# A change to a kernel

A Trainium2 kernel in Tile. Each change is traced through the code before it is run; then its result is given, and at the end why.

## The inputs

From the reference program:

~~~python
kernel_name = 'mk_decoder_preln_d2_seqx_r4_4db693'
~~~

The reference program's inputs, by name, type and shape:

~~~text
x: float32 [8, 256, 256]
ctx_2048: float32 [8, 256, 512]
itok_Bx1_68_817: int32 [8, 1]
L0_attn_Wq: float32 [256, 256]
L0_attn_bq: float32 [256]
L0_attn_Wk: float32 [256, 256]
L0_attn_bk: float32 [256]
L0_attn_Wv: float32 [256, 256]
L0_attn_bv: float32 [256]
L0_attn_Wo: float32 [256, 256]
L0_attn_bo: float32 [256]
L0_xattn_b: float32 [256]
L0_ffn_gate_w: float32 [256, 8]
L0_ffn_experts: float32 [8, 256, 256]
L1_attn_Wq: float32 [256, 256]
L1_attn_Wk: float32 [256, 256]
L1_attn_Wv: float32 [256, 256]
L1_attn_Wo: float32 [256, 256]
L1_xattn_Wq: float32 [256, 1024]
L1_xattn_Wkv: float32 [512, 2048]
L1_xattn_null_kv: float32 [2, 64]
L1_xattn_Wout: float32 [1024, 256]
L1_xattn_ln_scale: float32 [256]
L1_xattn_ln_bias: float32 [256]
L1_ffn_router_DE: float32 [256, 8]
L1_ffn_w1_eDF: float32 [8, 256, 704]
L1_ffn_w3_eDF: float32 [8, 256, 704]
L1_ffn_w2_eFD: float32 [8, 704, 256]
L1_ffn_ws1_DF: float32 [256, 704]
L1_ffn_ws3_DF: float32 [256, 704]
L1_ffn_ws2_FD: float32 [704, 256]
~~~

## The kernel

This version passes the check below. Parts that the changes do not touch are left out, as marked.

~~~python
import math
from contextlib import ExitStack
import numpy as np
import concourse.bass as bass
import concourse.tile as tile
from concourse import mybir
from concourse._compat import with_exitstack
from concourse.masks import make_identity
F32 = mybir.dt.float32
BF16 = mybir.dt.bfloat16
I32 = mybir.dt.int32
U32 = mybir.dt.uint32
# ... lines 13 to 17 left out
P = 128
B, S, D = 8, 256, 256
NT = B * S // P
H, HD = 16, 16
HP = 32
CTX = 512
XH, XD = 16, 64
E = 8
TOP = S // E
# ... lines 27 to 56 left out
def beyond(ctx: ExitStack, tc: tile.TileContext, out: bass.AP, pos_i, exp_i, xs, packs, yo, stored):
    nc = tc.nc
    one = ctx.enter_context(tc.tile_pool(name="o1", bufs=1))
    work = ctx.enter_context(tc.tile_pool(name="o2", bufs=2))
    mm = ctx.enter_context(tc.tile_pool(name="omm", bufs=2, space=PSUM))
    ident = one.tile([P, P], F32, name="ident")
    make_identity(nc, ident)
    full, tail = FF // P, FF % P
    for t in range(COMMON, TILES):
        xr = work.tile([P, D], F32, tag="xr", name="xr")
        nc.sync.dma_start(xr, xs[bass.ts(t, P), :])
        ps = mm.tile([P, 2, P], F32, tag="tr", name="tr")
        for c in range(2):
            nc.tensor.transpose(ps[:, c, :], xr[:, bass.ts(c, P)], ident)
        xrT = work.tile([P, 2, P], F32, tag="xrT", name="xrT")
        nc.scalar.copy(xrT, ps)
# ... lines 73 to 75 left out
        for g in range(2):
# ... lines 77 to 94 left out
            for i in range(NFC):
                nc.tensor.matmul(
                    y[half], mid[:, i, half], w2[:, i, :], start=i == 0, stop=i == NFC - 1, skip_group_check=True
                )
        yr = work.tile([P, D], F32, tag="yr", name="yr")
        nc.scalar.copy(yr, y)
# ... lines 101 to 124 left out
):
    nc = tc.nc
    const = ctx.enter_context(tc.tile_pool(name="const", bufs=1))
# ... lines 128 to 146 left out
    bs = wa.tile([P, 3, D], F32, name="bias")
# ... lines 148 to 161 left out
    ident = const.tile([P, P], F32, name="ident")
    make_identity(nc, ident)
# ... lines 164 to 170 left out
    nc.vector.tensor_reduce(
        mask4, ident.rearrange("p (g m d) -> p m g d", g=2, m=4), AX.XY, ALU.add
    )
    dens = const.tile([P, 3, NT, H], F32, name="dens")
# ... lines 175 to 199 left out
    def layernorm_T(b, work, mm):
# ... lines 201 to 203 left out
            last = normed(xn[:, t, :], x[:, 2 * b + t, :], mv, rs, t)
        return last, transposed(xn, work, mm, "xnT")
    def product(out, lhsT, rhs, start, stop):
        for h in (slice(0, 64), slice(64, P)):
            nc.tensor.matmul(out[h], lhsT[:, h], rhs, start=start, stop=stop, skip_group_check=True)
    def transposed(rows, work, mm, tag, dst=None):
        ps = mm.tile([P, 2, 2 * P], F32, tag="mm", name="tr")
        for t in range(2):
            for c in range(2):
                nc.tensor.transpose(ps[:, c, t * P : (t + 1) * P], rows[:, t, c * P : (c + 1) * P], ident)
        if dst is None:
            dst = work.tile([P, 2, 2 * P], F32, tag=tag, name=tag)
# ... lines 216 to 231 stand in the diff
            if m % 2:
                nc.scalar.activation(qm[:, m], ps, AF.Copy, scale=masks[:, m : m + 1])
# ... lines 234 to 240 stand in the diff
            for kt in range(2):
                q0 = P if causal and kt else 0
                n = S - q0
                st = scp.tile([P, 2, 2, S], F32, tag="sc", name="st")
                for i in range(2):
                    for g in range(2):
                        rows = slice(64 * g, 64 * g + 64)
                        nc.tensor.matmul(
                            st[:, g, i, :n],
                            kT[rows, c, bass.ts(kt, P)],
                            qm[rows, 2 * mq + i, c, q0:],
                            start=True,
                            stop=True,
                        )
                pT = work.tile([P, 2, 2, S], F32, tag="pT", name="pT", bufs=4)
                kb = {} if bias is None else {"bias": bias[:, kt : kt + 1]}
                nc.scalar.activation(pT[:, :, :, :n], st[:, :, :, :n], AF.Exp, scale=scale, **kb)
                if causal:
                    nc.gpsimd.affine_select(
                        out=pT[:, :, :, :P],
                        in_=pT[:, :, :, :P],
                        compare_op=ALU.is_ge,
                        fill=0.0,
                        base=0,
                        pattern=[[0, 2], [0, 2], [1, P]],
                        channel_multiplier=-1,
# ... lines 267 to 317 stand in the diff
            qc,
            qk.rearrange("p (h d) -> p h d", d=HD),
            cos[:, t, :].unsqueeze(1).to_broadcast([P, 2 * H, HD]),
            ALU.mult,
        )
        qs = work.tile([P, 2 * H, HD], F32, tag="qs", name="qs")
        if layer == 0:
            of = "p (h i s) -> p s h i"
            src, dst = qk.rearrange(of, s=2, i=HD // 2), qs.rearrange("p h (i s) -> p s h i", s=2)
            sn = sin0[:, t, :].rearrange("p (i s) -> p s i", s=2)
        else:
            of = "p (h s i) -> p s h i"
            src, dst = qk.rearrange(of, s=2, i=HD // 2), qs.rearrange("p h (s i) -> p s h i", s=2)
            sn = sin1[:, t, :].rearrange("p (s i) -> p s i", s=2)
        for s in range(2):
            nc.vector.tensor_tensor(
                dst[:, s],
                src[:, 1 - s],
                sn[:, s, :].unsqueeze(1).to_broadcast([P, 2 * H, HD // 2]),
                ALU.mult,
# ... lines 338 to 344 stand in the diff
            if self.layer == 0 and self.b > 1:
                load_x(self.b)
            if self.layer == 1:
                pack(self.b)
        def prepare(self):
            self.head, xnT = layernorm_T(self.b, work, mm)
            yield
            qkr = work.tile([P, 2, 2 * D], F32, tag="qkr", name="qkr")
            for t in range(2):
                cols = bass.ts(t, P)
                def projected(ps, lo, hi):
                    for c in range(2):
                        product(ps, xnT[:, c, cols], self.w[:, c, lo:hi], c == 0, c == 1)
                qk = mm.tile([P, 2 * D], F32, tag="mm", name="qk")
                projected(qk, 0, 2 * D)
                qc, qs = rotary(qk, t, self.layer, work)
                if self.bias is not None:
                    nc.gpsimd.tensor_tensor(qc, qc, self.bias[0][:, t, :], ALU.add)
                (nc.vector if t else nc.gpsimd).tensor_tensor(qkr[:, t, :], qc, qs, ALU.add)
                v = mm.tile([P, 2 * D], F32, tag="mm", name="v")
                projected(v[:, :D], 2 * D, 3 * D)
                put_values(nc.scalar.copy, self.v_pad, t, v[:, :D])
                yield
            self.kT = transposed(qkr[:, :, D:], work, mm, "kT")
            qps = mm.tile([P, 2, S], F32, tag="mm", name="qps")
            for t in range(2):
                for c in range(2):
                    nc.tensor.transpose(qps[:, c, bass.ts(t, P)], qkr[:, t, bass.ts(c, P)], ident)
# ... lines 373 to 385 stand in the diff
                if self.bias is not None:
                    nc.gpsimd.tensor_tensor(xt, xt, self.bias[1], ALU.add)
                ps = mm.tile([P, 2 * D], F32, tag="mm", name="ao")[:, :D]
                for c in range(2):
                    product(ps, attT[:, c, bass.ts(t, P)], self.wo[:, c, :], c == 0, c == 1)
                nc.vector.tensor_tensor(xt, xt, ps, ALU.add)
            yield
    kbias = const.tile([P, B, 2], F32, name="kbias")
    mask4a = const.tile([P, B, 4], F32, name="mask4a")
    tokid = const.tile([P, 2], F32, name="tokid")
    def key_tables():
        tok_i = const.tile([P, 2], I32, name="tok_i")
# ... lines 398 to 403 left out
        for t in range(2):
            hid = small.tile([P, B], F32, tag="hid", name="hid")
            nc.vector.tensor_scalar(hid, seq, tokid[:, t : t + 1], -1.0e12, ALU.is_le, ALU.mult)
            nc.vector.scalar_tensor_tensor(kbias[:, :, t], hid, keyb[:, t : t + 1], alive, ALU.add, ALU.mult)
        nc.vector.tensor_tensor(
            mask4a,
            mask4.unsqueeze(1).to_broadcast([P, B, 4]),
            alive.unsqueeze(2).to_broadcast([P, B, 4]),
            ALU.mult,
        )
    class CrossAttention:
        pieces = 1, 1
        def __init__(self, b, v_pad):
            self.b, self.v_pad = b, v_pad
        def load(self):
            self.kT = work.tile([P, 2, S], F32, tag="memk", name="memk")
            nc.sync.dma_start(self.kT, a["ctx_T"][self.b, :D].rearrange("(c p) t -> p c t", p=P))
            self.mem = work.tile([P, 2, D], F32, tag="memv", name="memv")
            nc.sync.dma_start(self.mem, a["ctx_2048"][self.b, :, D:].rearrange("(t p) f -> p t f", p=P))
        def prepare(self):
            b = self.b
            for t in range(2):
                put_values(nc.gpsimd.tensor_copy, self.v_pad, t, self.mem[:, t, :])
            xn = work.tile([P, 2, D], F32, tag="xn", name="xnx")
            mv, rs = norm_stats([x[:, 2 * b + t, :] for t in range(2)], 1e-5, small, "ln")
            qps = mm.tile([P, 2, S], F32, tag="mm", name="qpsx")
            for t in range(2):
                normed(xn[:, t, :], x[:, 2 * b + t, :], mv, rs, t)
                for c in range(2):
                    nc.tensor.transpose(qps[:, c, bass.ts(t, P)], xn[:, t, bass.ts(c, P)], ident)
# ... lines 434 to 446 stand in the diff
    padv = [padded_values(pads, f"padv{i}", engine) for i, engine in enumerate((nc.vector, nc.gpsimd))]
    work = first.enter_context(tc.tile_pool(name="aw", bufs=2))
    banks = ExitStack()
    mm = banks.enter_context(tc.tile_pool(name="amm", bufs=3, space=PSUM))
    scp = banks.enter_context(tc.tile_pool(name="asc", bufs=2, space=PSUM))
    op = banks.enter_context(tc.tile_pool(name="ao", bufs=1, space=PSUM))
    turned = pads.tile([P, 2, 2 * D], F32, name="turned")
    offset = pads.tile([P, D], F32, name="offset")
    def turn():
        for t in range(2):
            qc, qs = rotary(bs[:, :2, :].rearrange("p i d -> p (i d)"), t, 0, work)
            nc.vector.tensor_tensor(turned[:, t, :], qc, qs, ALU.add)
    def add_up():
        ps = mm.tile([P, 2 * D], F32, tag="mm", name="ps")[:, :D]
        bvw = work.tile([P, 2, P], F32, tag="qc", name="bvw")
        nc.vector.tensor_copy(bvw, bv.unsqueeze(2).to_broadcast([P, 2, P]))
# ... lines 463 to 472 left out
    def expert_tables():
# ... lines 474 to 477 left out
        nc.gpsimd.dma_start(xs.rearrange("(s p) d -> p s d", p=P), zero.unsqueeze(1).to_broadcast([P, TILES, D]))
        nc.gpsimd.dma_start(
            ye[COMMON * P :].rearrange("(s p) d -> p s d", p=P), zero.unsqueeze(1).to_broadcast([P, TILES - COMMON, D])
        )
        nc.gpsimd.dma_start(yo.rearrange("(s p) d -> p s d", p=P), zero.unsqueeze(1).to_broadcast([P, TILES - COMMON + 1, D]))
# ... lines 483 to 488 left out
        kps = mm.tile([P, 2, 2 * P], F32, tag="mm", name="kps")
        keycol = one.tile([P, 2], F32, name="keycol")
        for h in range(2):
            nc.tensor.transpose(kps[:, h, :P], key[:, bass.ts(h, P)], ident)
# ... lines 493 to 498 left out
    def chosen_experts(b0, nb):
        xn = bwork.tile([P, 2 * nb, D], F32, tag="xnb", name="xnb")
        g = bwork.tile([P, nb, 2, E], F32, tag="g", name="g")
        for b in range(nb):
# ... lines 503 to 505 left out
            xnT = transposed(xn[:, 2 * b : 2 * b + 2, :], work, mm, "xnT")
            yield
            lg = mm.tile([P, 2, D], F32, tag="mm", name="lg")
            for t in range(2):
                for c in range(2):
                    product(lg[:, t, :E], xnT[:, c, bass.ts(t, P)], gate[:, c, :], c == 0, c == 1)
            nc.vector.tensor_scalar(g[:, b], lg[:, :, :E], 1e-6, None, ALU.max)
            yield
        gt = bwork.tile([P, 2, nb, E], F32, tag="gt", name="gt")
        for it in range(8):
            cs = mm.tile([P, nb, E], F32, tag="mm", name="cs")
# ... lines 517 to 519 left out
            nc.vector.reciprocal(rc, cs)
            nc.vector.tensor_tensor(g, g, rc.unsqueeze(2).to_broadcast([P, nb, 2, E]), ALU.mult)
# ... lines 522 to 524 left out
            nc.vector.reciprocal(rr, rsum)
            dst = gt.rearrange("p t b e -> p b t e") if it == 7 else g
            nc.vector.tensor_tensor(dst, g, rr.unsqueeze(3).to_broadcast([P, nb, 2, E]), ALU.mult)
            yield
        vps = mm.tile([nb * E, S], F32, tag="mm", name="vps")
        for t in range(2):
            nc.tensor.transpose(vps[:, bass.ts(t, P)], gt[:, t].rearrange("p b e -> p (b e)"), ident)
        v = bwork.tile([nb * E, S], F32, tag="v", name="v")
        nc.scalar.copy(v, vps)
# ... lines 534 to 549 left out
        for _ in range(6):
            yield
        cps = mm.tile([P, 2, 2 * nb], F32, tag="mm", name="cps")
        for k in range(2):
            nc.tensor.transpose(cps[:, k, :], by_half[:, k, :], ident[: 2 * nb, : 2 * nb])
# ... lines 555 to 572 left out
        yield
        for b in range(nb):
# ... lines 575 to 579 left out
            yield
            rps = mm.tile([P, 2, S], F32, tag="mm", name="rps")
# ... lines 582 to 585 left out
            nc.scalar.copy(rT, rps)
            yield
            y = mm.tile([P, 2, D], F32, tag="mm", name="y")
            for e in range(E):
                rows = slice(TOP * (e % 4), TOP * (e % 4) + TOP)
                for c in range(2):
                    nc.tensor.matmul(
                        y[rows, e // 4, :],
# ... lines 594 to 602 left out
            yield
            back = mm.tile([P, 2, D], F32, tag="mm", name="back")
# ... lines 605 to 609 left out
            yield
# ... lines 611 to 644 left out
    def tables_x(wd, wq_x, wout_x, nkrow, nvcol):
        wn = wd.tile([P, 2, 2, XD], F32, name="wn")
        nc.gpsimd.memset(wn, 0.0)
        for k in range(2):
            byk = work.tile([P, XH, XD], F32, tag="pT", name="byk", bufs=4)
            nc.vector.tensor_tensor(
                byk,
                wq_x[:, k, :].rearrange("p (h d) -> p h d", d=XD),
                nkrow.unsqueeze(1).to_broadcast([P, XH, XD]),
# ... lines 654 to 659 left out
        nc.vector.tensor_reduce(own, ident.rearrange("p (g w) -> p g w", g=2), AX.X, ALU.add)
# ... lines 661 to 666 left out
        ps = mm.tile([P, 2, S], F32, tag="mm", name="nvw")
# ... lines 668 to 674 left out
    def beside(n):
        if n:
            yield from units[n - 1].end()
        if n + 1 < len(units):
            yield from units[n + 1].prepare()
    def all_experts():
        for i in range(B // 2):
            while done < 4 * i + 5:
                yield
            yield from chosen_experts(2 * i, 2)
            ready.append(i)
    done, ready = 0, []
    before = units[0].prepare()
    next(before)
    opening = ExitStack()
    opening.enter_context(tc.issue_after(units[0].head.ins))
# ... lines 691 to 699 left out
    for n, u in enumerate(units):
# ... lines 701 to 709 left out
        if n + 1 < len(units) and units[n + 1].__class__ is SelfAttention and units[n + 1].layer == 1:
# ... lines 711 to 716 left out
        m = (units[n - 1].pieces[1] if n else 0) + (units[n + 1].pieces[0] if n + 1 < len(units) else 0)
# ... lines 718 to 748 left out
    pool_s = w_s.enter_context(tc.tile_pool(name="ws", bufs=1))
# ... lines 750 to 752 left out
    def load_shared():
        router = pool_s.tile([P, 2, E], F32, name="router")
        nc.gpsimd.dma_start(router, a["L1_ffn_router_DE"].rearrange("(c p) e -> p c e", p=P))
        xnT = pool_s.tile([P, 2, B * S], F32, name="xnTe")
        ws13 = w_in(pool_s, a["L1_ffn_ws1_DF"], a["L1_ffn_ws3_DF"], "ws13")
        ws2 = w_out(ended(pool_s.tile([P, NFC, D], F32, name="ws2")), a["L1_ffn_ws2_FD"])
        shared.update(router=router, xnT=xnT, ws13=ws13, ws2=ws2)
    def hidden(mid, first, n, pair, silu):
        for i in range(NFC):
# ... lines 762 to 769 left out
            yield nc.vector.tensor_tensor(mid[:fw, i, :n], sl, h3, ALU.mult)
    def hidden_shared(q, pair, silu):
        def first(h, lo):
            for c in range(2):
                nc.tensor.matmul(
                    h, shared["ws13"][:, c, lo : lo + P], shared["xnT"][:, c, bass.ts(q, 2 * S)], start=c == 0, stop=c == 1
# ... lines 776 to 785 left out
    def routed_rows(b, xn, work):
        transposed(xn, work, mm, "", shared["xnT"][:, :, bass.ts(b, S)])
    def routed_scores(b):
        ps = mm.tile([P, 2, D], F32, tag="mm", name="sc")
        for t in range(2):
            for c in range(2):
                product(
                    ps[:, t, :E], shared["xnT"][:, c, bass.ts(2 * b + t, P)], shared["router"][:, c, :], c == 0, c == 1
# ... lines 794 to 822 left out
    def choices():
        best, rank, first, hot, ecol = (route[n] for n in ("best", "rank", "first", "hot", "ecol"))
        def wide(v):
            return v.unsqueeze(2).to_broadcast([P, NT, E])
        nc.vector.tensor_reduce(best, sc, AX.X, ALU.max)
        nc.vector.tensor_tensor(rank, sc, wide(best), ALU.is_equal)
        nc.vector.tensor_tensor(rank, rank, ecol.unsqueeze(1).to_broadcast([P, NT, E]), ALU.mult)
# ... lines 830 to 842 left out
        nc.vector.tensor_copy(route["before"].rearrange("p j e -> p (j e)"), counts[:, n : 2 * n])
        nc.vector.tensor_scalar(route["odd"], counts[:, 2 * n :], P - 0.5, None, ALU.is_lt)
    def null_cross_attention(phase):
        work = phase.enter_context(tc.tile_pool(name="d2", bufs=2))
        scale = XD**-0.5
        def features(dst, w, rows, copy):
            n = w.shape[1]
            for c2 in range(0, nc8, 2):
                ps = mm.tile([P, 2, S], F32, tag="mm", name="fm")
                for i in range(2):
                    for cc in range(n):
                        product(
                            ps[:, i, :], w[:, cc, (c2 + i) * P : (c2 + i + 1) * P], rows[:, cc, :], cc == 0, cc == n - 1
                        )
                copy(dst[:, c2 : c2 + 2, :], ps)
        def keys(b):
            ctxT = ctxs.tile([P, CTX // P, S], F32, tag="ctxT", name="ctxT")
            nc.sync.dma_start(ctxT, a["ctx_T"][b].rearrange("(c p) t -> p c t", p=P))
            kT = work.tile([P, nc8, S], F32, tag="kT", name="kTx", bufs=1)
            features(kT, wkv_x, ctxT, nc.scalar.copy)
            return ctxT, kT
        def vals(ctxT):
            v = work.tile([P, 2, XH, XD], F32, tag="vx", name="vx", bufs=1)
            for t in range(2):
                for hh in range(0, XH, 8):
                    ps = mm.tile([P, 8, XD], F32, tag="mm", name="vps")
# ... lines 869 to 877 left out
                    nc.scalar.copy(v[:, t, hh : hh + 8, :], ps)
            return v
        def queries(xnT):
            nps = mm.tile([P, 2, S], F32, tag="mm", name="nps")
            for k in range(2):
                product(nps[:, 0, :], wn[:, k].rearrange("p g w -> p (g w)"), xnT[:, k, :], k == 0, k == 1)
            qT = work.tile([P, nc8, S], F32, tag="qT", name="qTx", bufs=1)
            features(qT, wq_x, xnT, nc.vector.tensor_copy)
            en = work.tile([P, S], F32, tag="en", name="en")
            nc.scalar.activation(en, nps[:, 0, :], AF.Exp, scale=scale)
            return qT, en
        def weighted(kT, v, qT):
            def exp_scores(c):
                st = scp.tile([P, 2, 2, S], F32, tag="sc", name="stx")
                for kt in range(2):
                    for g in range(2):
                        rows = slice(XD * g, XD * (g + 1))
                        nc.tensor.matmul(
                            st[:, g, kt, :], kT[rows, c, bass.ts(kt, P)], qT[rows, c, :], start=True, stop=True
                        )
                pT = work.tile([P, 2, 2, S], F32, tag="pT", name="pTx", bufs=4)
                nc.scalar.activation(pT, st, AF.Exp, scale=scale)
# ... lines 900 to 902 left out
            oT = work.tile([P, nc8, S], F32, tag="oT", name="oT", bufs=1)
            den = op.tile([P, S], F32, tag="o", name="den")
            def sums(c, both):
                for g in range(2):
                    nc.tensor.matmul(
# ... lines 908 to 912 left out
                        skip_group_check=True,
# ... lines 914 to 917 left out
            for c2 in range(0, nc8, 2):
# ... lines 919 to 923 left out
                o = mm.tile([P, 2, S], F32, tag="mm", name="ox")
                for i, (pT, _) in enumerate(now):
                    for kt in range(2):
                        for g in range(2):
                            nc.tensor.matmul(
                                o[XD * g : XD * (g + 1), i, :],
                                v[:, kt, 2 * (c2 + i) + g, :],
                                pT[:, g, kt, :],
                                start=kt == 0,
                                stop=kt == 1,
                                skip_group_check=True,
                            )
                (nc.vector.tensor_copy if c2 % 4 else nc.scalar.copy)(oT[:, c2 : c2 + 2, :], o)
# ... lines 937 to 939 left out
            return oT, den
        def reciprocals(b, den, en):
            r = work.tile([P, S], F32, tag="rx", name="rx")
            nc.vector.tensor_tensor(r, den, en, ALU.add)
            nc.vector.reciprocal(r, r)
# ... lines 945 to 960 left out
        def in_range():
            for k in range(3):
                v = dens[:, k].rearrange("p t h -> p (t h)")
# ... lines 964 to 968 left out
        def divide(oT, rs):
            for c2 in range(0, nc8, 2):
                (nc.vector if c2 % 4 else nc.gpsimd).tensor_tensor(
                    oT[:, c2 : c2 + 2, :], oT[:, c2 : c2 + 2, :], rs[:, c2 : c2 + 2, :], ALU.mult
                )
        def outward(b, oT, en):
            y = work.tile([P, 2, D], F32, tag="y", name="yx")
            ps = mm.tile([P, 2, D], F32, tag="mm", name="wo")
            for t in range(2):
                cols = bass.ts(t, P)
                product(ps[:, t, :], en[:, cols], nvw, True, False)
                for c in range(nc8):
                    product(ps[:, t, :], oT[:, c, cols], wout_x[:, c, :], False, c == nc8 - 1)
            nc.scalar.copy(y, ps)
# ... lines 983 to 996 left out
        _, xnT = layernorm_T(0, work, mm)
        ctxT, kT = keys(0)
        v = vals(ctxT)
        qT, en = queries(xnT)
        load_shared()
        order = ExitStack()
        for b in range(B):
            more = b + 1 < B
            oT, den = weighted(kT, v, qT)
            if more:
                _, xnT = layernorm_T(b + 1, work, mm)
# ... lines 1008 to 1018 left out
            if more:
                ctxT, kT = keys(b + 1)
# ... lines 1021 to 1028 left out
            divide(oT, rs)
            outward(b, oT, old)
            if more:
                qT, en = queries(xnT)
# ... lines 1033 to 1046 left out
    def token_experts(phase):
        one = phase.enter_context(tc.tile_pool(name="e1", bufs=1))
        work = phase.enter_context(tc.tile_pool(name="e2", bufs=2))
        wts = phase.enter_context(tc.tile_pool(name="e3", bufs=4))
        mm = phase.enter_context(tc.tile_pool(name="emm", bufs=4, space=PSUM))
# ... lines 1052 to 1059 left out
            ps = mm.tile([P, 2 * D], F32, tag="mm", name="out")[:, :D]
# ... lines 1061 to 1090 left out
        for k in range(2):
            nc.vector.tensor_tensor(
                over[:, k * E : (k + 1) * E, :],
                total.unsqueeze(2).to_broadcast([P, E, NT]),
                route["jcol"][:, k * NT : (k + 1) * NT].unsqueeze(1).to_broadcast([P, E, NT]),
# ... lines 1096 to 1116 left out
        def each(v):
            return v.unsqueeze(1).to_broadcast([P, NT, E])
        place, left = one.tile([P, NT, E], F32, name="places"), route["rank"]
        nc.vector.tensor_tensor(place, rank_in, route["before"], ALU.add)
# ... lines 1121 to 1128 left out
        def put_rows(j):
# ... lines 1130 to 1135 left out
            for other in puts:
                tc.declare_no_dep(put.ins, other.ins, reason="other rows")
# ... lines 1138 to 1144 left out
        for k in range(2):
            nc.vector.tensor_tensor(
                past[:, :, k, :],
                tcol.unsqueeze(2).to_broadcast([P, n_at, E - 1]),
                begin[:, k, 1:].unsqueeze(1).to_broadcast([P, n_at, E - 1]),
# ... lines 1150 to 1173 left out
        def rows(t):
            xr = work.tile([P, D], F32, tag="xr", name="xr", bufs=4)
            get = nc.gpsimd.dma_start(xr, xs[bass.ts(t, P), :])
            for put in puts:
                tc.add_manual_dep(get.ins, put.ins.name, landed, reason="a tile's rows come from any token")
# ... lines 1179 to 1193 left out
        def turned(tiles):
            ps = mm.tile([P, 2, 2 * P], F32, tag="mm", name="xrp")
            n = P * len(tiles)
            for i, xr in enumerate(tiles):
                for c in range(2):
                    nc.tensor.transpose(ps[:, c, bass.ts(i, P)], xr[:, bass.ts(c, P)], ident)
            xrT = work.tile([P, 2, 2 * P], F32, tag="xrT", name="xrT")
            nc.scalar.copy(xrT[:, :, :n], ps[:, :, :n])
# ... lines 1202 to 1212 left out
        def outof(t, mid, sets):
            ps = mm.tile([P, 2 * D], F32, tag="mm", name="out")[:, :D]
            for i in range(NFC):
                for k, h in enumerate((slice(0, 64), slice(64, P))):
                    nc.tensor.matmul(
# ... lines 1218 to 1222 left out
                        skip_group_check=True,
                    )
            yr = work.tile([P, D], F32, tag="yr", name="yr")
            nc.scalar.copy(yr, ps)
            nc.scalar.dma_start(ye[bass.ts(t, P), :], yr)
        def slots(order, beside):
            n = len(order)
            xr = [rows(t) for t in order[:2]]
# ... lines 1231 to 1234 left out
            xr = [rows(t) for t in order[2:4]]
            ahead = into(sets[0], xrT[0])
            for i, t in enumerate(order):
# ... lines 1238 to 1242 left out
                if i + 2 < n and i % 2 == 0:
                    xrT += turned(xr)
                    xr = [rows(t) for t in order[i + 4 : i + 6]]
# ... lines 1246 to 1280 left out
def general(ctx: ExitStack, tc: tile.TileContext, a: dict, out: bass.AP):
    nc = tc.nc
    const = ctx.enter_context(tc.tile_pool(name="const", bufs=1))
# ... lines 1284 to 1296 left out
    def attention_weights(layer, bias):
        n = f"l{layer}"
# ... lines 1299 to 1302 left out
        if not bias:
# ... lines 1304 to 1306 left out
        for i, v in enumerate(("bq", "bk", "bv", "bo")):
            nc.scalar.dma_start(bs[0:1, i * D : (i + 1) * D], a[f"L{layer}_attn_{v}"].rearrange("(o d) -> o d", o=1))
# ... lines 1309 to 1324 left out
    ident = const.tile([P, P], F32, name="ident")
    make_identity(nc, ident)
    identb = const.tile([P, P], BF16, name="identb")
    nc.vector.tensor_copy(identb, ident)
# ... lines 1329 to 1367 left out
    def layernorm_T(b, work, mm):
# ... lines 1369 to 1372 left out
        return xn, transposed(xn, work, mm, "xnT")
    def transposed(rows, work, mm, tag, dst=None):
        ps = mm.tile([P, 2, 2 * P], F32, tag="mm", name="tr")
        for t in range(2):
            for c in range(2):
                nc.tensor.transpose(ps[:, c, t * P : (t + 1) * P], rows[:, t, c * P : (c + 1) * P], ident)
        if dst is None:
            dst = work.tile([P, 2, 2 * P], F32, tag=tag, name=tag)
        nc.scalar.copy(dst, ps)
        return dst
    def padded(pool, shift, name):
        t = pool.tile([P, 2, 2 * H, HP], F32, name=name)
        nc.gpsimd.memset(t, 0.0)
        for i in range(2):
            nc.gpsimd.memset(t[:, i, H:, shift : shift + 1], 1.0)
            if shift > HD:
                nc.gpsimd.memset(t[:, i, :H, HD : HD + 1], 1.0)
        return t
    def heads_to_partitions(pad, t, which, ps_pool):
        ps = ps_pool.tile([P, 4, P], F32, tag="mm", name="hT")
        for c in range(4):
            v = pad[:, t, which * H + 4 * c : which * H + 4 * c + 4, :].rearrange("p h w -> p (h w)")
            nc.tensor.transpose(ps[:, c, :], v, ident)
        return ps
    def attention(pad, shift, v_aug, scale, causal, pools):
        work, mm, smp, stp, op = pools
        kT = work.tile([P, 4, S], F32, tag="kT", name="kT")
# ... lines 1400 to 1402 left out
        for t in range(2):
            cols = bass.ts(t, P)
            nc.scalar.copy(kT[:, :, cols], heads_to_partitions(pad, t, 1, mm))
            nc.gpsimd.tensor_copy(kTb[:, :, cols], kT[:, :, cols])
            nc.vector.tensor_copy(qTb[:, :, cols], heads_to_partitions(pad, t, 0, mm))
        for t in range(2):
            nk = P * (t + 1) if causal else S
            for j in range(4):
                for cc in range(2):
                    sm = smp.tile([P, 2, S], F32, tag="sm", name="sm")
                    for i in range(2):
                        c = 2 * cc + i
                        nc.tensor.matmul(
                            sm[:, i, :nk],
                            qTb[HP * j : HP * j + shift, c, bass.ts(t, P)],
                            kTb[HP * j : HP * j + shift, c, :nk],
                            start=True,
                            stop=not causal,
                        )
                        if causal:
                            nc.tensor.matmul(sm[:, i, nk - P : nk], identb, mask_qk, start=False, stop=True)
                    to = pad[:, t, :H, shift].rearrange("p (c j) -> p c j", j=4)
# ... lines 1425 to 1427 left out
            nc.scalar.copy(qT[:, :, bass.ts(t, P)], heads_to_partitions(pad, t, 0, mm))
        o = [op.tile([P, H, HD + 1], F32, tag="o", name="o") for _ in range(2)]
        q0 = P if causal else 0
        n = 2 * S - q0
        def scores(h):
            c, rows = h // 4, slice(HP * (h % 4), HP * (h % 4) + shift + 1)
            st = stp.tile([P, 2 * S], F32, tag="st", name="st")
            pT = work.tile([P, 2 * S], F32, tag="pT", name="pT", bufs=4)
            nc.tensor.matmul(st[:, :S], kT[rows, c, :P], qT[rows, c, :], start=True, stop=not causal)
            if causal:
                nc.tensor.matmul(st[:, :P], identb, mask_kq, start=False, stop=True)
            nc.tensor.matmul(st[:, S:n], kT[rows, c, P:], qT[rows, c, q0:], start=True, stop=not causal)
            if causal:
                nc.tensor.matmul(st[:, S:n], identb, mask_kq, start=False, stop=True)
            nc.scalar.activation(pT[:, :n], st[:, :n], AF.Exp, scale=scale)
            return pT
        def values(h, pT):
            for t in range(2):
                tiles = range(t + 1) if causal else range(2)
                for kt in tiles:
                    at = kt * S + t * P - (q0 if kt else 0)
                    nc.tensor.matmul(
                        o[t][:, h, :], pT[:, at : at + P], v_aug[:, kt, h, :], start=kt == 0, stop=kt == tiles[-1]
                    )
        pTs = [scores(0)]
        for h in range(H):
            if h + 1 < H:
                pTs.append(scores(h + 1))
            values(h, pTs.pop(0))
        return o
    def divided(dst, o, n, width):
        r = small.tile([P, n], F32, tag="den", name="den")
        nc.vector.reciprocal(r, o[:, :, width])
        nc.vector.tensor_tensor(
            dst.rearrange("p (h d) -> p h d", d=width),
            o[:, :, :width],
            r.unsqueeze(2).to_broadcast([P, n, width]),
            ALU.mult,
        )
    def self_attention(b, layer, w, wo, bias, pad, pools):
        work, mm = pools[:2]
        _, xnT = layernorm_T(b, work, mm)
        v_aug = work.tile([P, 2, H, HD + 1], F32, tag="v_aug", name="v_aug")
        nc.gpsimd.memset(v_aug[:, :, :, HD : HD + 1], 1.0)
        for t in range(2):
            cols = bass.ts(t, P)
            def projected(ps, lo, hi):
                if bias is not None:
                    nc.tensor.matmul(ps, onesrow, bias[:, lo:hi], start=True, stop=False)
                for c in range(2):
                    nc.tensor.matmul(
                        ps, xnT[:, c, cols], w[:, c, lo:hi], start=bias is None and c == 0, stop=c == 1
                    )
            qk = mm.tile([P, 2 * D], F32, tag="mm", name="qk")
            projected(qk, 0, 2 * D)
            v = mm.tile([P, 2 * D], F32, tag="mm", name="v")
            projected(v[:, :D], 2 * D, 3 * D)
            nc.scalar.copy(v_aug[:, t, :, :HD], v[:, :D].rearrange("p (h d) -> p h d", d=HD))
            qc = work.tile([P, 2 * H, HD], F32, tag="qc", name="qc")
            nc.vector.tensor_tensor(
                qc,
                qk.rearrange("p (h d) -> p h d", d=HD),
                cos[:, t, :].unsqueeze(1).to_broadcast([P, 2 * H, HD]),
                ALU.mult,
            )
            qs = work.tile([P, 2 * H, HD], F32, tag="qs", name="qs")
            if layer == 0:
# ... lines 1495 to 1501 left out
            for s in range(2):
                nc.vector.tensor_tensor(
                    dst[:, s],
                    src[:, 1 - s],
                    sn[:, s, :].unsqueeze(1).to_broadcast([P, 2 * H, HD // 2]),
# ... lines 1507 to 1509 left out
        o = attention(pad, HD, v_aug, 1.0 / math.sqrt(HD), layer == 1, pools)
        att = work.tile([P, 2, D], F32, tag="att", name="att")
        for t in range(2):
            divided(att[:, t, :], o[t], H, HD)
        attT = transposed(att, work, mm, "attT")
        for t in range(2):
            ps = mm.tile([P, 2 * D], F32, tag="mm", name="ao")[:, :D]
            if bias is not None:
                nc.tensor.matmul(ps, onesrow, bias[:, 3 * D : 4 * D], start=True, stop=False)
            for c in range(2):
                nc.tensor.matmul(
                    ps, attT[:, c, bass.ts(t, P)], wo[:, c, :], start=bias is None and c == 0, stop=c == 1
# ... lines 1522 to 1527 left out
    kbias = const.tile([P, B, 2], F32, name="kbias")
    rscale = math.sqrt(HD)
    for t in range(2):
# ... lines 1531 to 1534 left out
        nc.vector.scalar_tensor_tensor(kbias[:, :, t], hid, kb, alive, ALU.add, ALU.mult)
    def cross_attention(b, pad, pools):
        work, mm = pools[:2]
        mem = work.tile([P, 2, CTX], F32, tag="mem", name="mem")
        nc.sync.dma_start(mem, a["ctx_2048"][b].rearrange("(t p) f -> p t f", p=P))
        v_aug = work.tile([P, 2, H, HD + 1], F32, tag="v_aug", name="v_augx")
        nc.gpsimd.memset(v_aug[:, :, :, HD : HD + 1], 1.0)
        mv, rs = norm_stats([x[:, 2 * b + t, :] for t in range(2)], 1e-5, small, "ln")
        for t in range(2):
            heads = mem[:, t, :].rearrange("p (s h d) -> p s h d", s=2, d=HD)
            nc.gpsimd.tensor_copy(v_aug[:, t, :, :HD], heads[:, 1])
            nc.gpsimd.tensor_scalar(pad[:, t, H:, :HD], heads[:, 0], alive[:, b : b + 1], None, ALU.mult)
            nc.gpsimd.tensor_copy(pad[:, t, H:, HD], kbias[:, b, t : t + 1].to_broadcast([P, H]))
            normed(pad[:, t, :H, :HD], x[:, 2 * b + t, :].rearrange("p (h d) -> p h d", d=HD), mv, rs, t)
        o = attention(pad, HD + 1, v_aug, 1.0 / rscale, False, pools)
        att = work.tile([P, 2, D], F32, tag="att", name="attx")
        for t in range(2):
            divided(att[:, t, :], o[t], H, HD)
            nc.gpsimd.tensor_tensor(x[:, 2 * b + t, :], x[:, 2 * b + t, :], att[:, t, :], ALU.add)
# ... lines 1554 to 1561 left out
    with ExitStack() as phase:
# ... lines 1563 to 1566 left out
        for b in range(B):
            self_attention(b, 0, wqkv0, wo0, bias0, pad_s[b % 2], pools)
            cross_attention(b, pad_x[b % 2], pools)
            if b == 0:
# ... lines 1571 to 1574 left out
                nc.gpsimd.dma_start(
                    xs.rearrange("(s p) d -> p s d", p=P), zero.unsqueeze(1).to_broadcast([P, SLOTS, D])
                )
    def chosen_experts(phase):
        one = phase.enter_context(tc.tile_pool(name="b1", bufs=1))
        work = phase.enter_context(tc.tile_pool(name="b2", bufs=2))
        mm = phase.enter_context(tc.tile_pool(name="bmm", bufs=2, space=PSUM))
# ... lines 1582 to 1586 left out
        for b in range(B):
# ... lines 1588 to 1590 left out
            xnT = transposed(xn[:, 2 * b : 2 * b + 2, :], work, mm, "xnT")
            for t in range(2):
                for c in range(2):
                    nc.tensor.matmul(
                        lg[:, 2 * b + t, :], xnT[:, c, bass.ts(t, P)], gate[:, c, :], start=c == 0, stop=c == 1
# ... lines 1596 to 1599 left out
        for it in range(8):
# ... lines 1601 to 1604 left out
            nc.vector.reciprocal(rc, cs)
            nc.vector.tensor_tensor(g, g, rc.unsqueeze(2).to_broadcast([P, B, 2, E]), ALU.mult)
# ... lines 1607 to 1609 left out
            nc.vector.reciprocal(rr, rsum)
            dst = gt.rearrange("p t b e -> p b t e") if it == 7 else g
            nc.vector.tensor_tensor(dst, g, rr.unsqueeze(3).to_broadcast([P, B, 2, E]), ALU.mult)
        vps = sums.tile([B * E, S], F32, tag="sum", name="vps")
        for t in range(2):
            nc.tensor.transpose(vps[:, bass.ts(t, P)], gt[:, t].rearrange("p b e -> p (b e)"), ident)
        v = one.tile([B * E, S], F32, name="v")
        nc.scalar.copy(v, vps)
# ... lines 1618 to 1634 left out
        for k in range(2):
            nc.tensor.transpose(cps[:, k, :], by_half[:, k, :], ident[: 2 * B, : 2 * B])
# ... lines 1637 to 1642 left out
        kps = mm.tile([P, 2, 2 * P], F32, tag="mm", name="kps")
        keycol = one.tile([P, 2], F32, name="keycol")
        later = one.tile([P, 2, S], F32, name="later")
        for h in range(2):
            nc.tensor.transpose(kps[:, h, :P], key[:, bass.ts(h, P)], ident)
# ... lines 1648 to 1670 left out
        for b in range(B):
# ... lines 1672 to 1676 left out
            rps = mm.tile([P, 2, S], F32, tag="mm", name="rps")
# ... lines 1678 to 1683 left out
            nc.scalar.copy(rT, rps)
            y = yps.tile([P, 2, D], F32, tag="y", name="y")
            for e in range(E):
                rows = slice(TOP * (e % 4), TOP * (e % 4) + TOP)
                for c in range(2):
                    nc.tensor.matmul(
                        y[rows, e // 4, :],
# ... lines 1691 to 1713 left out
    def null_cross_attention(phase):
        one = phase.enter_context(tc.tile_pool(name="d1", bufs=1))
        work = phase.enter_context(tc.tile_pool(name="d2", bufs=2))
        mm = phase.enter_context(tc.tile_pool(name="dmm", bufs=2, space=PSUM))
# ... lines 1718 to 1732 left out
        halves = ident.rearrange("p (g w) -> p g w", g=2)
# ... lines 1734 to 1743 left out
        of_head = ident[:, :XH].rearrange("p (g c) -> p c g", g=2)
        for g in range(2):
            nc.vector.tensor_tensor(
                nval.rearrange("p (c g) d -> p g c d", g=2)[:, g],
                of_head[:, :, g].unsqueeze(2).to_broadcast([P, nc8, XD + 1]),
                nv.unsqueeze(1).to_broadcast([P, nc8, XD + 1]),
# ... lines 1750 to 1754 left out
        nc.vector.tensor_copy(sel, sel8.unsqueeze(2).to_broadcast([P, nc8, P]))
# ... lines 1756 to 1761 left out
        for b in range(B):
            ctxT = work.tile([P, CTX // P, S], F32, tag="ctxT", name="ctxT")
            nc.sync.dma_start(ctxT, a["ctx_T"][b].rearrange("(c p) t -> p c t", p=P))
            kT = work.tile([P, nc8, S], F32, tag="kT", name="kTx")
# ... lines 1766 to 1768 left out
            def features(dst, dstb, w, rows, copy):
                n = w.shape[1]
                for c2 in range(0, nc8, 2):
                    ps = mm.tile([P, 2, S], F32, tag="mm", name="fm")
                    for i in range(2):
                        for cc in range(n):
                            nc.tensor.matmul(
                                ps[:, i, :],
                                w[:, cc, (c2 + i) * P : (c2 + i + 1) * P],
                                rows[:, cc, :],
# ... lines 1779 to 1781 left out
                    copy(dst[:, c2 : c2 + 2, :], ps)
                    nc.gpsimd.tensor_copy(dstb[:, c2 : c2 + 2, :], dst[:, c2 : c2 + 2, :])
            features(kT, kTb, wkv_x, ctxT, nc.scalar.copy)
            v_aug = work.tile([P, 2, XH, XD + 1], F32, tag="v_aug", name="v_augn")
            nc.gpsimd.memset(v_aug[:, :, :, XD : XD + 1], 1.0)
            for t in range(2):
                for hh in range(0, XH, 8):
                    ps = mm.tile([P, 8, XD], F32, tag="mm", name="vps")
# ... lines 1790 to 1798 left out
                    nc.scalar.copy(v_aug[:, t, hh : hh + 8, :XD], ps)
            _, xnT = layernorm_T(b, work, mm)
            features(qT, qTb, wq_x, xnT, nc.vector.tensor_copy)
            shift = shifts[b % 2]
            for t in range(2):
                cols = bass.ts(t, P)
                ns = mm.tile([P, 2 * S], F32, tag="mm", name="ns")[:, :XH]
# ... lines 1806 to 1808 left out
                for g in range(2):
                    rows = slice(XD * g, XD * (g + 1))
# ... lines 1811 to 1819 left out
            tps = mm.tile([P, 4 * S], BF16, tag="mm", name="tps")
# ... lines 1821 to 1824 left out
            scale = XD**-0.5
            nps = mm.tile([P, 2 * S], F32, tag="mm", name="nps")[:, :S]
# ... lines 1827 to 1831 left out
            oT = work.tile([P, nc8, S], F32, tag="oT", name="oT", bufs=1)
            def exp_scores(c):
                pTs = []
                for g in range(2):
                    rows = slice(XD * g, XD * (g + 1))
# ... lines 1837 to 1853 left out
            for c in range(nc8):
                pTs = ahead
# ... lines 1856 to 1873 left out
                ops = mm.tile([P, 2 * S], F32, tag="mm", name="ops")[:, :S]
# ... lines 1875 to 1879 left out
                ps = mm.tile([P, 2 * D], F32, tag="mm", name="wo")[:, :D]
# ... lines 1881 to 1893 left out
    def token_experts(phase):
        one = phase.enter_context(tc.tile_pool(name="e1", bufs=1))
        work = phase.enter_context(tc.tile_pool(name="e2", bufs=2))
        wts = phase.enter_context(tc.tile_pool(name="e3", bufs=2))
        mm = phase.enter_context(tc.tile_pool(name="emm", bufs=2, space=PSUM))
# ... lines 1899 to 1916 left out
        xnT = one.tile([P, 2, B * S], F32, name="xnTe")
# ... lines 1918 to 1953 left out
        count, before = counts[:, 0], counts[:, 1]
# ... lines 1955 to 1973 left out
        rows = one.tile([P, E], F32, name="rowse")
# ... lines 1975 to 2017 left out
            ps = mm.tile([P, 2 * D], F32, tag="mm", name="out")[:, :D]
# ... lines 2019 to 2036 left out
            ps = mm.tile([P, 2, 2 * P], F32, tag="mm", name="xrp")
# ... lines 2038 to 2087 left out
~~~

## The check

Each version is built for the chip and then run in the instruction-level simulator with its race detector on. The run must end, and the outputs must be finite and agree with the reference within bounds. A version can fail by a data race, a semaphore race, a deadlock, NaN or inf, wrong values, a read of memory that it has not written, or a refusal by the build. The simulator fills memory that was never written with NaN and refuses most reads of bytes that still belong to an earlier tile. Tile gives a tile its slot at its first write; tiles of one tag take their slots in the order in which the code first writes them, while other ready work may be reordered; a deadlock over slots is found when the kernel is built.

## Change 1, to the kernel above

~~~diff
--- before.py
+++ after.py
@@ -216,16 +216,11 @@
         nc.scalar.copy(dst, ps)
         return dst
     def padded_values(pool, name, engine):
-        t = pool.tile([P, 2, 8, 4, HP], F32, name=name)
-        engine.memset(t, 0.0)
-        engine.memset(t[:, :, :, 0:4:3, HD : HD + 1], 1.0)
+        t = pool.tile([P, 2, H, HD + 1], F32, name=name)
+        engine.memset(t[:, :, :, HD:], 1.0)
         return t
     def put_values(engine_copy, v_pad, t, v):
-        for g in range(2):
-            engine_copy(
-                v_pad[:, t, :, 3 * g, :HD].rearrange("p (c m) d -> p c m d", c=2),
-                v.rearrange("p (c g m d) -> p g c m d", c=2, g=2, m=4)[:, g],
-            )
+        engine_copy(v_pad[:, t, :, :HD], v.rearrange("p (h d) -> p h d", d=HD))
     def masked_queries(work, ps, masks):
         qm = work.tile([P, 4, 2, S], F32, tag="qm", name="qm")
         for m in range(4):
@@ -234,7 +229,7 @@
             else:
                 nc.vector.tensor_scalar(qm[:, m], ps, masks[:, m : m + 1], None, ALU.mult)
         return qm
-    def attention(kT, qm, v_pad, scale, causal, bias):
+    def attention(kT, qm, v_pad, scale, causal, bias, dens):
         def scores(grp):
             c, mq = divmod(grp, 2)
             pTs = []
@@ -267,51 +262,47 @@
                     )
                 pTs.append(pT)
             return pTs
-        oT = work.tile([P, 4, S], F32, tag="oT", name="oT")
+        att = work.tile([P, 2, D], F32, tag="att", name="att")
         def values(grp, pTs, o):
             c, mq = divmod(grp, 2)
-            for kt in range(2):
-                q0 = P if causal and kt else 0
-                for g in range(2):
-                    for i in range(2):
-                        nc.tensor.matmul(
-                            o[64 * i : 64 * i + 64, mq, q0:],
-                            v_pad[:, kt, 4 * c + 2 * mq + i, 2 * g : 2 * g + 2, :],
-                            pTs[kt][:, g, i, : S - q0],
-                            start=kt == 0 and g == 0,
-                            stop=kt == 1 and g == 1,
-                            skip_group_check=True,
-                        )
+            for g in range(2):
+                for i in range(2):
+                    head = 4 * g + 2 * mq + i
+                    for t in range(2):
+                        kts = 1 if causal and t == 0 else 2
+                        for kt in range(kts):
+                            for h in range(2):
+                                q = t * P + 64 * h - (P if causal and kt else 0)
+                                nc.tensor.matmul(
+                                    o[64 * h : 64 * h + 64, t, head, :],
+                                    pTs[kt][:, g, i, q : q + 64],
+                                    v_pad[:, kt, 8 * c + head, :],
+                                    start=kt == 0,
+                                    stop=kt == kts - 1,
+                                    skip_group_check=True,
+                                )
+        def weighted(c, o):
+            r = dens[:, :, 8 * c : 8 * c + 8]
+            nc.vector.reciprocal(r, o[:, :, :, HD])
+            nc.vector.tensor_tensor(
+                att[:, :, c * P : (c + 1) * P].rearrange("p t (h d) -> p t h d", d=HD),
+                o[:, :, :, :HD],
+                r.unsqueeze(3).to_broadcast([P, 2, 8, HD]),
+                ALU.mult,
+            )
         ahead = scores(0)
         yield
         for grp in range(4):
             now = ahead
             if grp % 2 == 0:
-                o = op.tile([P, 2, S], F32, tag="o", name="o")
+                o = op.tile([P, 2, 8, HD + 1], F32, tag="o", name="o")
             if grp + 1 < 4:
                 ahead = scores(grp + 1)
                 yield
             values(grp, now, o)
             if grp % 2:
-                (nc.vector.tensor_copy if grp == 1 else nc.scalar.copy)(oT[:, grp - 1 : grp + 1, :], o)
-            yield oT
-    def rows_of(oT, dens):
-        att = work.tile([P, 2, D], F32, tag="att", name="att")
-        for t in range(2):
-            ps = mm.tile([P, 4, P], F32, tag="mm", name="oR")
-            for k in range(4):
-                nc.tensor.transpose(ps[:, k, :], oT[:, k, bass.ts(t, P)], ident)
-            rows = ps.rearrange("p k (i g w) -> p (k i g) w", i=2, g=2)
-            r = dens[:, t, :]
-            nc.vector.reciprocal(r, rows[:, :, HD])
-            for c in range(2):
-                nc.vector.tensor_tensor(
-                    att[:, t, c * P : (c + 1) * P].rearrange("p (g m d) -> p m g d", g=2, m=4),
-                    rows[:, 8 * c : 8 * c + 8, :HD].rearrange("p (m g) d -> p m g d", g=2),
-                    r[:, 8 * c : 8 * c + 8].rearrange("p (m g) -> p m g", g=2).unsqueeze(3).to_broadcast([P, 4, 2, HD]),
-                    ALU.mult,
-                )
-        return att
+                weighted(grp // 2, o)
+            yield att
     def rotary(qk, t, layer, work):
         qc = work.tile([P, 2 * H, HD], F32, tag="qc", name="qc")
         nc.vector.tensor_tensor(
@@ -338,7 +329,7 @@
             )
         return qc.rearrange("p h d -> p (h d)"), qs.rearrange("p h d -> p (h d)")
     class SelfAttention:
-        pieces = 4, 3
+        pieces = 4, 2
         def __init__(self, b, layer, w, wo, bias, v_pad):
             self.b, self.layer, self.w, self.wo, self.bias, self.v_pad = b, layer, w, wo, bias, v_pad
         def load(self):
@@ -373,13 +364,12 @@
             self.qm = masked_queries(work, qps, mask4)
             yield
         def core(self):
-            for self.oT in attention(self.kT, self.qm, self.v_pad, 1.0 / math.sqrt(HD), self.layer == 1, None):
+            d = dens[:, 2 * self.layer, 2 * self.b : 2 * self.b + 2]
+            for self.att in attention(self.kT, self.qm, self.v_pad, 1.0 / math.sqrt(HD), self.layer == 1, None, d):
                 yield
         def end(self):
             b = self.b
-            att = rows_of(self.oT, dens[:, 2 * self.layer, 2 * b : 2 * b + 2])
-            yield
-            attT = transposed(att, work, mm, "xnT")
+            attT = transposed(self.att, work, mm, "xnT")
             yield
             for t in range(2):
                 xt = x[:, 2 * b + t, :]
@@ -434,13 +424,13 @@
             self.qm = masked_queries(work, qps, mask4a[:, b, :])
             yield
         def core(self):
-            for self.oT in attention(self.kT, self.qm, self.v_pad, HD**-0.5, False, kbias[:, self.b, :]):
+            d = dens[:, 1, 2 * self.b : 2 * self.b + 2]
+            for self.att in attention(self.kT, self.qm, self.v_pad, HD**-0.5, False, kbias[:, self.b, :], d):
                 yield
         def end(self):
             b = self.b
-            att = rows_of(self.oT, dens[:, 1, 2 * b : 2 * b + 2])
-            for t in range(2):
-                nc.gpsimd.tensor_tensor(x[:, 2 * b + t, :], x[:, 2 * b + t, :], att[:, t, :], ALU.add)
+            for t in range(2):
+                nc.gpsimd.tensor_tensor(x[:, 2 * b + t, :], x[:, 2 * b + t, :], self.att[:, t, :], ALU.add)
             yield
     first = ExitStack()
     pads = first.enter_context(tc.tile_pool(name="pads", bufs=1))
~~~

### Trace

1. Hunks in order.
 - `padded_values`: the tile goes from [P,2,8,4,32] to [P,2,16,17]; the zero memset is dropped and only `t[:, :, :, HD:]` gets 1.0.
 - `put_values`: one copy into `v_pad[:, t, :, :HD]`.
 - `attention`: new `dens` parameter; `att` (tag "att") replaces `oT`.
 - `values`: pT becomes stationary and v moving; output `o[64h:64h+64, t, head, :]`; `o` is [P,2,8,17] in pool `ao`, tag "o".
 - `weighted`: reciprocal and multiply straight from PSUM; `rows_of` and its "mm" tiles are removed.
 - `SelfAttention.pieces` goes from 4,3 to 4,2; both `core` and `end` methods are rewired to `self.att`.

2. Who writes the `v_pad` bytes now that the zero fill is gone? Per t and head the row has 17 words. Word 16 comes from the memset of `HD:` over both t and all 16 heads. Words 0..15 come from `put_values`, called for t=0 and t=1 in `prepare` of each class. The source is [P,256] and `"p (h d) -> p h d"` gives [P,16,16], equal to the destination. `values` reads `v_pad[:, kt, 8 * c + head, :]`, 17 words, all written. The copies never touch word 16, so reuse of a pad by later units keeps the ones. The old pad columns that needed zeros no longer exist.

3. Does `head` name the head that pT holds? `mask4` comes from `"p (g m d) -> p m g d"`, so mask m keeps partitions 64g+16m+d. `scores` fills `st[:, g, i]` from rows 64g..64g+63, chunk c, mask 2mq+i. That is feature 128c+64g+16(2mq+i)+d, head 8c+4g+2mq+i. The new code has `head = 4 * g + 2 * mq + i` and reads v at 8c+head. First: grp=0, g=0, i=0 gives head 0. Middle: grp=1 (c=0, mq=1), g=1, i=0 gives 6. Last: grp=3 (c=1, mq=1), g=1, i=1 gives 7, global 15. These agree.

4. Query columns. Non-causal: q = 128t+64h, so 0, 64, 128, 192 over S=256. Causal t=0: `kts` is 1, kt=0, q = 0, 64, inside the triangle-masked first 128 columns. Causal t=1, kt=0: q = 128, 192, where all keys 0..127 are visible. Causal t=1, kt=1: q = 0, 64 after subtracting P; that pT was written for n=128 columns, queries 128..255, with the triangle applied to `:P`. The skipped t=0, kt=1 pair is fully masked. No column past n is read.

5. Operand shapes: lhsT [128,64], rhs [128,17], output [64,17]. Contraction runs over 128 keys and the output starts at partition 0 or 64, in column with its half. The word offset is 17·(8t+head), a multiple of 4 bytes. The tile takes 2·8·17·4 = 1088 bytes, within one 2048-byte bank. PSUM total: `amm` 3 banks, `asc` 2 tiles of 4096 bytes = 4 banks, `ao` 1, so 8, as before.

6. Can a start flag destroy an open sum? The Trainium skill's PSUM page says `first_mm` clears the bits of the whole bank over the 32-partition quadrants written, not the data. For one head and t the issue order is kt0 h0 (start, quadrants 0-1), kt0 h1 (start, quadrants 2-3), kt1 h0 (adds), kt1 h1 (adds). The only start between kt0 h0 and kt1 h0 touches quadrants 2-3. The next head's or next t's start comes after kt1 in those quadrants, and finished sums keep their data. In the causal t=0 case the single matmul is start and stop together.

7. Could matmuls on a pT that is ready early be moved between kt0 and kt1 of one head? In the new order, head 1's kt=0 needs only `pTs[0]`, whereas head 0's kt=1 needs `pTs[1]`. All of them write one bank of one tensor. Dependencies are kept at bank level, and two TensorE accesses to one bank are held to queue order, so traced order stands. The PSUM page adds that matmuls start and complete in program order. This rests on the tracker's bank granularity covering same-engine pairs, and that is the main residual doubt.

8. Are all of `o`'s read elements written? `weighted` runs at grp=1 and grp=3. Before grp=1, mq=0 gave heads 0,1,4,5 and mq=1 gave 2,3,6,7, each for both t and both halves. `o[:, :, :, HD]` and `:HD` therefore cover written words. grp=2 takes a new `o` whose first write waits for both VectorE reads of the earlier one; those reads depend only on earlier work, so no cycle forms.

9. VectorE operands. Reciprocal: output `dens[:, :, 8c:8c+8]` [P,2,8], input [P,2,8] strided in PSUM. Multiply: one PSUM input [P,2,8,16], one SBUF broadcast [P,2,8,16], output `att` slice [P,2,8,16]. Only one tensor input lies in PSUM, as the PSUM page requires; each has three free dims; fp32 throughout. The reciprocal feeds the multiply on the same engine, where the Trainium skill warns that the drain alone does not make a read after write safe; Tile tracks `dens` and supplies the wait.

10. Output order and `dens`. Old `att` columns were (g m d) in a chunk; new ones are (h d) with h=4g+m, the same. `dens` is now indexed by true head instead of the old permuted one. The printed reader flattens t and h through `"p t h -> p (t h)"`; its remaining lines are left out. All entries of k=0,1,2 are still filled for 2b and 2b+1 and both c. The parameter named `dens` shadows the outer one, and each caller passes the [P,2,H] slice computed in `core`, so the three-dim index is right.

11. Generator values. `for self.att in attention(...)` receives None at the bare `yield`s. The last trip is grp=3, where `grp + 1 < 4` is false, so the last value is `att`. `end` of that unit runs in `beside` of the next, after its core has finished. The yield count of `attention` is unchanged: 1+2+2+2+1.

12. `pieces`: `SelfAttention.end` now yields after `transposed` and once at the end, 2; `prepare` yields 1+2+1 = 4. Constant 4,2 matches. Cross `end` yields once, matching 1,1.

13. Slot lifetime of "att", `aw` bufs=2: unit n's tile is read in `end(n)` beside core(n+1), which writes the second slot. Unit n+2's first write comes after `end(n)` in code order, so its wait points backwards only. The pT tag keeps 4 slots: two now, two ahead, and values(grp) precedes scores(grp+2). Removing the "mm" transposes only relieves that tag. SBUF shrinks: each pad goes from 8192 to 2176 bytes, and `oT` at 4096 bytes per slot disappears.

14. Remaining users: the printed callers of `rows_of` are both rewritten, and the null phase's `oT` is its own local. The driver body at lines 718 to 748 is left out and is not judged.

15. Weighing: no fault was reached. The riskiest new access is the sequence of per-head starts into one shared bank, closed by the loop nest `for kt` inside the head and `t` loops, with disjoint quadrants for the two `h`, plus queue order on TensorE. The forecast is a pass.

Verdict before the run: it passes the check (chance of passing: 90 in 100).

### Result

The version passed the check. It also gave the right result on a Trainium2 chip.

## Why change 1 passed

A near version produced NaN or inf:

~~~text
NonfiniteError: dens_111 has 28672 nonfinite elements, 87.5%
~~~

From that version to this one:

~~~diff
--- before.py
+++ after.py
@@ -266,12 +266,12 @@
         def values(grp, pTs, o):
             c, mq = divmod(grp, 2)
-            for kt in range(2):
-                q0 = P if causal and kt else 0
-                for g in range(2):
-                    for i in range(2):
-                        head = 4 * g + 2 * mq + i
-                        for t in range(q0 // P, 2):
+            for g in range(2):
+                for i in range(2):
+                    head = 4 * g + 2 * mq + i
+                    for t in range(2):
+                        kts = 1 if causal and t == 0 else 2
+                        for kt in range(kts):
                             for h in range(2):
-                                q = t * P + 64 * h - q0
+                                q = t * P + 64 * h - (P if causal and kt else 0)
                                 nc.tensor.matmul(
                                     o[64 * h : 64 * h + 64, t, head, :],
@@ -279,5 +279,5 @@
                                     v_pad[:, kt, 8 * c + head, :],
                                     start=kt == 0,
-                                    stop=kt == 1 or causal and t == 0,
+                                    stop=kt == kts - 1,
                                     skip_group_check=True,
                                 )
~~~

The riskiest place is `o`, one PSUM bank that holds 16 sums (two `t`, eight heads) per partition. The PSUM skill page gives the rule: a start clears the written bits of the whole bank over the quadrants written, and a later matmul without start then overwrites. In `values` each head and `t` runs both `kt` before the next start. The only start in between is the other `h`, on the other two quadrants. Finished sums keep their data.

The near version put `for kt in range(2)` outermost. In a non-causal `values` call, eight head/`t` sums were started in the same quadrants before any `kt=1` matmul. Seven lost their bits and kept only the `kt=1` part. The eighth, `g=1, i=1, t=1`, added correctly. 7/8 is the message's 87.5%: 28672 of 32768 = 128·2·8·16, the shape in which the multiply in `weighted` reads `dens`.

The message names no operation. Likely it is a cross-attention unit: `kbias` holds `-1.0e12` for masked keys, so if keys 128 to 255 are all masked in one `b`, its `kt=1` denominator is 0 and `reciprocal` gives inf. Layer 0 passes no bias and the causal diagonal is positive, so those sums would be finite but wrong.

The trace in hindsight. The forecast was right. Step 6 decided it: it names the bank-wide clearing and walks the four matmuls of one head, and step 15 ranks the same access as the riskiest. Step 7's "so traced order stands" rests on the tracker's bank granularity covering two TensorE accesses to one bank of `o`. Step 15 leans on the same point. The other steps hold. Recounted: 1088 bytes for `o`, 8 PSUM banks, 8 yields in `attention`, pads of 8192 and then 2176 bytes. Step 7 did name this as its main residual doubt; the pass and the right result on the chip show no harm in the order that was built. Step 10 did not see all readers of `dens` and step 14 did not judge the left-out driver body; the pass settles both for this check.

To carry over. When several accumulation groups share a PSUM bank and its quadrants, check the loop order: every matmul of one group must be issued before another group's `start=True` in those quadrants.
